# A change to a kernel

A Trainium2 kernel in Tile. Each change is traced through the code before it is run; then its result is given, and at the end why.

## The kernel

This version passes the check below.

~~~python
import math
from contextlib import ExitStack
import concourse.bass as bass
import concourse.tile as tile
from concourse import mybir
from concourse.masks import make_identity
from concourse._compat import with_exitstack
F16 = mybir.dt.float16
F32 = mybir.dt.float32
AF = mybir.ActivationFunctionType
ALU = mybir.AluOpType
AX = mybir.AxisListType
PSUM = bass.MemoryType.PSUM
DRAM = bass.MemoryType.DRAM
P = 128
XS = 1.0
WS = 256.0
KS = 64.0
QS = 16.0
PS = 4096.0
VS = 64.0
START = """
    load1 wkv x0 load0 x1 lw1 w1 load2 make0 a1 make2 proj0 load3 a1 a0 make1 norm0 a0 make3 turn0 lwq2
    proj1 load4 norm1 a1 a1 turn1 proj2 load5 a1 make4 a1 norm2 lwq0 a0 a0 proj3 make5 load7 norm3 a0
    turn2 wq0 turn3 proj4 a1 make7 a0 norm4 turn4 proj5 norm5 wq2 a1 a0 turn5 proj7 a0 norm7 turn7 make6
    qproj0 proj6 norm6 qproj1 qnorm0 qnorm1 turn6 qturn0 qturn1
"""
@with_exitstack
def tile_decoder(ctx: ExitStack, tc: tile.TileContext, x, cx, Wq1, bq1, Wk1, bk1, Wv1, bv1,
                 Wq, Wk, Wv, Wo, qnw, knw, rw, rb, eb, out):
    nc = tc.nc
    B, S, E = x.shape
    L = cx.shape[1]
    D1, H1 = Wq1.shape[1:]
    G1 = Wk1.shape[2]
    J1 = H1 // G1
    NC = E // P
    KVH = Wk.shape[1] // P
    G = Wq.shape[1] // Wk.shape[1]
    NQ = S // P
    NF = L // P
    REM = L - NF * P
    NT = NF + NQ + 1
    NPAIR = (NT + 1) // 2
    TL = NF // 2
    NEX = rw.shape[0]
    assert NF % 2 == 0 and NQ == 2 and 0 < REM < P and NC == 4 and G == 4 and NT == 15
    M1 = D1 * G1
    const = ctx.enter_context(tc.tile_pool(name="const", bufs=1))
    p1 = ctx.enter_context(tc.tile_pool(name="p1", bufs=1))
    p2 = ctx.enter_context(tc.tile_pool(name="p2", bufs=2))
    pst = ctx.enter_context(tc.tile_pool(name="pst", bufs=3))
    pkv = ctx.enter_context(tc.tile_pool(name="pkv", bufs=3))
    pS = ctx.enter_context(tc.tile_pool(name="pS", bufs=8))
    pP = ctx.enter_context(tc.tile_pool(name="pP", bufs=5))
    dr = ctx.enter_context(tc.tile_pool(name="dr", bufs=1, space=DRAM))
    psu = ctx.enter_context(tc.tile_pool(name="psu", bufs=6, space=PSUM))
    psm = ctx.enter_context(tc.tile_pool(name="psm", bufs=1, space=PSUM))
    psv = ctx.enter_context(tc.tile_pool(name="psv", bufs=1, space=PSUM))
    def tps(name):
        return psu.tile([P, 512], F32, tag="u", name=name)
    def split(dst_h, dst_l, src, scale, eng=None):
        nc.scalar.activation(dst_h, src, AF.Copy, scale=scale)
        if scale == 1.0:
            (eng or nc.vector).tensor_tensor(dst_l, src, dst_h, ALU.subtract)
        else:
            nc.vector.scalar_tensor_tensor(dst_l, src, scale, dst_h, ALU.mult, ALU.subtract)
    ident = const.tile([P, P], F32, name="ident")
    make_identity(nc, ident)
    lnps = const.tile([P, 1], F32, name="lnps")
    nc.gpsimd.memset(lnps, math.log(PS))
    mhalf = const.tile([P, 8], F32, name="mhalf")
    nc.gpsimd.memset(mhalf, -0.5)
    wb = const.tile([P, P], F32, name="wb")
    wb2 = p2.tile([P, P], F32, tag="kn", name="wb2", bufs=2)
    nc.sync.dma_start(out=wb, in_=qnw.rearrange("(o d) -> o d", o=1).broadcast_to([P, P]))
    nc.sync.dma_start(out=wb2, in_=knw.rearrange("(o d) -> o d", o=1).broadcast_to([P, P]))
    nc.vector.scalar_tensor_tensor(wb, wb, KS / math.sqrt(P), wb2, ALU.mult, ALU.mult)
    y = [[const.tile([P, E], F32, name=f"y_{b}_{i}") for i in range(NQ)] for b in range(B)]
    done = set()
    U = KVH * B
    def eng(k):
        return nc.gpsimd if k else nc.vector
    W1 = p1.tile([P, 2, NC, 3 * M1], F16, tag="w1", name="W1")
    b1 = p1.tile([P, 3 * M1], F32, tag="b1", name="b1")
    st = {}
    def prep1_load():
        for c in range(0, NC, 2):
            st[c] = pS.tile([P, 2, D1 * H1], F32, tag="S", name=f"w1q_{c}")
            nc.sync.dma_start(out=st[c], in_=Wq1[c * P:(c + 2) * P].rearrange("(c p) d h -> p c (d h)", p=P))
        st[-1] = pS.tile([P, 2, NC, M1], F32, tag="S", name="w1kv")
        nc.sync.dma_start(out=st[-1][:, 0], in_=Wk1.rearrange("(c p) d h -> p c (d h)", p=P))
        nc.sync.dma_start(out=st[-1][:, 1], in_=Wv1.rearrange("(c p) d h -> p c (d h)", p=P))
        st[-2] = bqt = p2.tile([P, D1 * H1], F32, tag="qn", name="bqt", bufs=1)
        nc.sync.dma_start(out=bqt, in_=bq1.rearrange("(o d) h -> o (d h)", o=1).broadcast_to([P, D1 * H1]))
        nc.sync.dma_start(out=b1[:, M1:2 * M1], in_=bk1.rearrange("(o d) h -> o (d h)", o=1).broadcast_to([P, M1]))
        nc.sync.dma_start(out=b1[:, 2 * M1:], in_=bv1.rearrange("(o d) h -> o (d h)", o=1).broadcast_to([P, M1]))
    def prep1():
        bqt = st[-2]
        done.add("w1")
        for c in range(0, NC, 2):
            wf = p2.tile([P, 2, M1], F32, tag="w1f", name=f"w1f_{c}", bufs=1)
            nc.vector.tensor_reduce(wf, st[c].rearrange("p c (m j) -> p c m j", j=J1), AX.X, ALU.add)
            split(W1[:, 0, c:c + 2, 0:M1], W1[:, 1, c:c + 2, 0:M1], wf, WS)
        for j in range(2):
            o = (1 + j) * M1
            split(W1[:, 0, :, o:o + M1], W1[:, 1, :, o:o + M1], st[-1][:, j], WS)
        nc.vector.tensor_reduce(b1[:, 0:M1], bqt.rearrange("p (m j) -> p m j", j=J1), AX.X, ALU.add)
    def layernorm(dst, src, name, eng=None):
        st = p2.tile([P, 6], F32, tag="bnst", name=f"bnst_{name}")
        nc.vector.bn_stats(st, src)
        mv = p2.tile([P, 2], F32, tag="bnmv", name=f"bnmv_{name}")
        nc.vector.bn_aggr(mv, st)
        nc.vector.tensor_scalar(mv[:, 1:2], mv[:, 1:2], 1e-5, None, ALU.add)
        rs = p2.tile([P, 1], F32, tag="bnrs", name=f"bnrs_{name}")
        nc.gpsimd.tensor_tensor(rs, mv[:, 1:2], mhalf[:, 0:1], ALU.pow)
        (eng or nc.vector).tensor_scalar(dst, src, mv[:, 0:1], rs, ALU.subtract, ALU.mult)
    def stage1(b, i):
        n = f"{b}_{i}"
        xt = p2.tile([P, E], F32, tag="xt", name=f"xt_{n}")
        nc.sync.dma_start(out=xt, in_=x[b, i * P:(i + 1) * P, :])
        yield
        tp = tps(f"x1tp_{n}")
        for c in range(NC):
            nc.tensor.transpose(tp[:, c * P:(c + 1) * P], xt[:, c * P:(c + 1) * P], ident)
        xT = p1.tile([P, 2, NC * P], F16, tag="xT", name=f"xT_{n}")
        split(xT[:, 0, :], xT[:, 1, :], tp, XS)
        yield
        assert "w1" in done
        ps = psu.tile([P, 512], F32, tag="u", name=f"p1_{n}")
        mm3(ps[:, :3 * M1], [(xT[:, 0, c * P:(c + 1) * P], xT[:, 1, c * P:(c + 1) * P],
                              W1[:, 0, c, :], W1[:, 1, c, :]) for c in range(NC)])
        if b == 0:
            big = pP.tile([P, 1024], F32, tag="P", name=f"big_{n}")
            qkv = big[:, 0:3 * M1].rearrange("p (a m) -> p a m", a=3)
        else:
            qkv = p1.tile([P, 3, M1], F32, tag="qkv", name=f"qkv_{n}")
        nc.vector.scalar_tensor_tensor(qkv.rearrange("p a m -> p (a m)"), ps[:, :3 * M1], 1.0 / (XS * WS), b1,
                                       ALU.mult, ALU.add)
        yield
        qv = qkv[:, 0, :].rearrange("p (d g) -> p d g", g=G1)
        kv = qkv[:, 1, :].rearrange("p (d g) -> p d g", g=G1)
        vv = qkv[:, 2, :].rearrange("p (e g) -> p g e", g=G1)
        DH = D1 // 2
        if b == 0:
            sc = big[:, 384:640].rearrange("p (d e) -> p d e", d=D1)
            ot = big[:, 640:768].rearrange("p (d g) -> p d g", d=D1)
            mx = big[:, 768:816].rearrange("p (a d) -> p a d", a=3)
        else:
            sc = p1.tile([P, D1, D1], F32, tag="sc", name=f"sc_{n}")
            mx = p1.tile([P, 3, D1], F32, tag="mx1", name=f"mx_{n}")
            ot = p1.tile([P, D1, G1], F32, tag="ot", name=f"ot_{n}")
        for k in range(2):
            dd = slice(k * DH, (k + 1) * DH)
            pr = pS.tile([P, DH, D1, G1], F32, tag="S", name=f"pr_{n}_{k}")
            sh = [P, DH, D1, G1]
            eng(b > 0 or k > 0).tensor_tensor(pr, qv[:, dd].unsqueeze(2).broadcast_to(sh), kv.unsqueeze(1).broadcast_to(sh), ALU.mult)
            nc.vector.tensor_reduce(sc[:, dd], pr, AX.X, ALU.add)
            yield
        nc.vector.tensor_reduce(mx[:, 0, :], sc, AX.X, ALU.max)
        nc.vector.tensor_tensor(sc, sc, mx[:, 0, :].unsqueeze(2).broadcast_to([P, D1, D1]), ALU.subtract)
        nc.scalar.activation(sc, sc, AF.Exp, scale=1.0 / math.sqrt(D1))
        nc.vector.tensor_reduce(mx[:, 1, :], sc, AX.X, ALU.add)
        nc.vector.reciprocal(mx[:, 2, :], mx[:, 1, :])
        yield
        for k in range(2):
            dd = slice(k * DH, (k + 1) * DH)
            pr = pS.tile([P, DH, G1, D1], F32, tag="S", name=f"pr2_{n}_{k}")
            sh = [P, DH, G1, D1]
            eng(b > 0 or k > 0).tensor_tensor(pr, sc[:, dd].unsqueeze(2).broadcast_to(sh), vv.unsqueeze(1).broadcast_to(sh), ALU.mult)
            nc.vector.tensor_reduce(ot[:, dd], pr, AX.X, ALU.add)
            yield
        nc.vector.tensor_tensor(ot, ot, mx[:, 2, :].unsqueeze(2).broadcast_to([P, D1, G1]), ALU.mult)
        nc.vector.tensor_tensor(xt.rearrange("p (m j) -> p m j", j=J1), xt.rearrange("p (m j) -> p m j", j=J1),
                                ot.rearrange("p d g -> p (d g)").unsqueeze(2).broadcast_to([P, M1, J1]), ALU.add)
        layernorm(y[b][i], xt, f"1_{n}")
        done.add(("x1", b, i))
        yield
    def mm3(dst, quads, start=True, stop=True, skip=False):
        n = len(quads)
        for k, (ah, al, bh, bl) in enumerate(quads):
            nc.tensor.matmul(dst, ah, bh, start=start and k == 0, stop=False, skip_group_check=skip)
            nc.tensor.matmul(dst, ah, bl, start=False, stop=False, skip_group_check=skip)
            nc.tensor.matmul(dst, al, bh, start=False, stop=stop and k == n - 1, skip_group_check=skip)
    Wt = {}
    def wprep_kv(h):
        s = pst.tile([P, NC, 2 * P], F32, tag="st", name=f"st_kv_{h}")
        nc.sync.dma_start(out=s[:, :, 0:P], in_=Wk[:, h * P:(h + 1) * P].rearrange("(c p) d -> p c d", p=P))
        nc.sync.dma_start(out=s[:, :, P:], in_=Wv[:, h * P:(h + 1) * P].rearrange("(c p) d -> p c d", p=P))
        w = Wt["kv", h] = p2.tile([P, 2, NC, 2 * P], F16, tag="wkv", name=f"wkv_{h}")
        split(w[:, 0], w[:, 1], s, WS)
    def wload_q(h, a):
        s = Wt["sq", h, a] = pst.tile([P, 2, G * P], F32, tag="st", name=f"st_q_{h}_{a}")
        nc.sync.dma_start(out=s, in_=Wq[a * P:(a + 2) * P, h * G * P:(h + 1) * G * P].rearrange("(c p) d -> p c d", p=P))
    def wprep_q(h, a):
        if ("sq", h, a) not in Wt:
            wload_q(h, a)
        if a == 0:
            Wt["q", h] = p1.tile([P, 2, NC, G * P], F16, tag="wq", name=f"wq_{h}")
        w, s = Wt["q", h], Wt["sq", h, a]
        split(w[:, 0, a:a + 2], w[:, 1, a:a + 2], s, WS)
    def wprep_o(h):
        w = p1.tile([P, 2, G, E], F16, tag="wo", name=f"wo_{h}")
        Wt["o", h] = w
        for a in range(0, G, 2):
            s = pst.tile([P, 2, E], F32, tag="st", name=f"st_o_{h}_{a}")
            r0 = (h * G + a) * P
            nc.sync.dma_start(out=s, in_=Wo[r0:r0 + 2 * P, :].rearrange("(c p) d -> p c d", p=P))
            split(w[:, 0, a:a + 2], w[:, 1, a:a + 2], s, WS)
    kvd = [[dr.tile([P, 2 * 2 * NC * P], F16, name=f"kvd_{b}_{p}") for p in range(NPAIR)] for b in range(B)]
    kvt = {}
    RW = 2 * NC * P
    def nk(t):
        return REM if t == NT - 1 else P
    def kview(tile_, t):
        o = (t % 2) * 2 * NC * P
        return tile_[:, o:o + 2 * NC * P].rearrange("p (l c k) -> p l c k", l=2, c=NC)[:, :, :, :nk(t)]
    def tiles_of(p):
        return [t for t in (2 * p, 2 * p + 1) if t < NT]
    src = {}
    def kv_load(u, p):
        h, b = divmod(u, B)
        if h > 0:
            kt = kvt[u, p] = pkv.tile([P, 2 * 2 * NC * P], F16, tag="kv", name=f"kv_{u}_{p}")
        w = RW if p == NPAIR - 1 else 2 * 2 * NC * P
        if h > 0:
            nc.sync.dma_start(out=kt[:, :w], in_=kvd[b][p][:, :w])
            return
        if p == TL:
            return
        s = (pS if u == 0 else pst).tile([P, 2, E], F32, tag="S" if u == 0 else "st", name=f"cst_{b}_{p}")
        src[b, p] = s
        if p == NPAIR - 1:
            nc.sync.dma_start(out=s[:REM, 0, :], in_=cx[b, NF * P:, :])
        else:
            nc.sync.dma_start(out=s, in_=cx[b, 2 * p * P:(2 * p + 2) * P, :].rearrange("(t p) e -> p t e", p=P))
    def kv_make(u, p):
        h, b = divmod(u, B)
        if h > 0:
            return
        kt = kvt[u, p] = pkv.tile([P, 2 * 2 * NC * P], F16, tag="kv", name=f"kv_{u}_{p}")
        assert p != TL or {("x1", b, 0), ("x1", b, 1)} <= done
        if u == 0 and p in (0, TL):
            for t in tiles_of(p):
                k = nk(t)
                tp = tps(f"kvtp_{b}_{t}")
                for c in range(NC):
                    sc = y[b][t - NF][:, c * P:(c + 1) * P] if p == TL else src[b, p][:k, t % 2, c * P:(c + 1) * P]
                    nc.tensor.transpose(tp[:, c * k:(c + 1) * k], sc, ident[:k, :k])
                v = kview(kt, t)
                split(v[:, 0], v[:, 1], tp[:, :NC * k].rearrange("p (c k) -> p c k", c=NC), XS)
        else:
            nat = (pP if u == 0 else p1).tile([P, 2, 2, E], F16, tag="P" if u == 0 else "nat", name=f"nat_{b}_{p}")
            n, k = len(tiles_of(p)), nk(2 * p)
            if k < P:
                nc.gpsimd.memset(nat[64:, 0], 0.0)
            for e, j in enumerate(range(n) if p == TL else (slice(0, n),)):
                sc = y[b][j] if p == TL else src[b, p][:k, j]
                split(nat[:k, j, 0], nat[:k, j, 1], sc, XS, eng(p == TL or u == 0))
            nc.sync.dma_start(out=kt[:, :n * 2 * NC * P].rearrange("p (a k) -> p a k", k=P),
                              in_=nat[:, :n].rearrange("p j l e -> p (j l e)"), transpose=True)
        w = RW if p == NPAIR - 1 else 2 * 2 * NC * P
        if KVH > 1:
            nc.sync.dma_start(out=kvd[b][p][:, :w], in_=kt[:, :w])
    KT, VT, QT = {}, {}, {}
    kns, qns = {}, {}
    PW = XS * WS
    kring = [const.tile([P, NT, 2, P], F16, name=f"KT_{i}") for i in range(2)]
    VR = 19
    vring = [(const.tile([P, 2, P + 2], F16, name=f"Vh_{i}"), const.tile([P, 2, P], F16, name=f"Vl_{i}")) for i in range(VR)]
    for i in range(VR):
        nc.gpsimd.memset(vring[i][0][:, :, P:P + 1], 1.0)
    vcount, vuse = [0], []
    def proj_new(u):
        KT[u] = kring[u % 2]
        QT[u] = p2.tile([P, NQ, 2, G, P], F16, tag="QT", name=f"QT_{u}")
    def kv_proj(u, p):
        h, b = divmod(u, B)
        wkv = Wt["kv", h]
        ts_ = tiles_of(p)
        n = len(ts_)
        k = nk(ts_[0])
        ps = psu.tile([P, 2, 2 * P], F32, tag="u", name=f"kvp_{u}_{p}")
        for j, t in enumerate(ts_):
            v = kview(kvt[u, p], t)
            mm3(ps[:k, j, :], [(v[:, 0, c], v[:, 1, c], wkv[:, 0, c], wkv[:, 1, c]) for c in range(NC)])
        ss = p2.tile([P, 2], F32, tag="kss", name=f"kss_{u}_{p}")
        kn = p2.tile([P, 2, P], F32, tag="kn", name=f"kn_{u}_{p}", bufs=2)
        for j in range(n):
            nc.scalar.activation(kn[:k, j, :], ps[:k, j, 0:P], AF.Square, accum_out=ss[:k, j:j + 1])
        rk = p2.tile([P, 2], F32, tag="krk", name=f"krk_{u}_{p}")
        nc.gpsimd.tensor_scalar(ss[:k, :n], ss[:k, :n], 1.0 / (P * QS * QS), 1e-6 * PW * PW / (QS * QS), ALU.mult, ALU.add)
        nc.gpsimd.tensor_tensor(rk[:k, :n], ss[:k, :n], mhalf[:k, :n], ALU.pow)
        if vcount[0] >= VR:
            assert ("pv", *vuse[vcount[0] - VR]) in done
        vuse.append((u, p))
        vh, vl = VT[u, p] = vring[vcount[0] % VR]
        vcount[0] += 1
        nc.scalar.activation(vh[:k, :n, 0:P], ps[:k, :n, P:], AF.Copy, scale=VS / PW)
        nc.vector.scalar_tensor_tensor(vl[:k, :n, :], ps[:k, :n, P:], VS / PW, vh[:k, :n, 0:P],
                                       ALU.mult, ALU.subtract)
        kns[u, p] = (kn, rk, ps)
    def kv_n(u, p):
        kn, rk, ps = kns.pop((u, p))
        ts_ = tiles_of(p)
        n, k = len(ts_), nk(ts_[0])
        kh = kns[u, p] = p2.tile([P, 2, 2, P], F16, tag="kh", name=f"kh_{u}_{p}", bufs=2)
        if k < P:
            nc.gpsimd.memset(kh[64:, 0], 0.0)
        for j in range(n):
            nc.scalar.activation(kh[:k, j, 0, :], ps[:k, j, 0:P], AF.Copy, scale=rk[:k, j:j + 1])
        for j in range(n):
            nc.vector.scalar_tensor_tensor(kh[:k, j, 1, :], ps[:k, j, 0:P], rk[:k, j:j + 1], kh[:k, j, 0, :],
                                           ALU.mult, ALU.subtract)
    def kv_tr(u, p):
        assert u < 2 or ("qk", 4 * u - 5, NPAIR - 1) in done
        done.add(("k", u, p))
        kh = kns.pop((u, p))
        ts_ = tiles_of(p)
        n, t0 = len(ts_), ts_[0]
        nc.sync.dma_start(out=KT[u][:, t0:t0 + n].rearrange("p j l k -> p (j l) k"),
                          in_=kh[:, :n].rearrange("p j l d -> p (j l d)"), transpose=True)
    def q_proj(u, i):
        h, b = divmod(u, B)
        wq = Wt["q", h]
        ps = psu.tile([P, G, P], F32, tag="u", name=f"qp_{u}_{i}")
        v = kview(kvt[u, TL], NF + i)
        mm3(ps.rearrange("p g d -> p (g d)"), [(v[:, 0, c], v[:, 1, c], wq[:, 0, c], wq[:, 1, c]) for c in range(NC)])
        ss = p2.tile([P, G], F32, tag="qss", name=f"qss_{u}_{i}")
        qn = p2.tile([P, G, P], F32, tag="qn", name=f"qn_{u}_{i}", bufs=1)
        for g in range(G):
            nc.scalar.activation(qn[:, g, :], ps[:, g, :], AF.Square, accum_out=ss[:, g:g + 1])
        rq = p2.tile([P, G], F32, tag="qrq", name=f"qrq_{u}_{i}")
        nc.gpsimd.tensor_scalar(ss, ss, 1.0 / P, 1e-6 * PW * PW, ALU.mult, ALU.add)
        nc.gpsimd.tensor_tensor(rq, ss, mhalf[:, :G], ALU.pow)
        qns[u, i] = (qn, rq, ps)
    def q_n(u, i):
        qn, rq, ps = qns[u, i]
        for g in range(G):
            nc.vector.scalar_tensor_tensor(qn[:, g, :], ps[:, g, :], rq[:, g:g + 1], wb, ALU.mult, ALU.mult)
    def q_tr(u, i):
        done.add(("q", u, i))
        qn = qns.pop((u, i))[0]
        qh = p2.tile([P, 2, G, P], F16, tag="qh", name=f"qh_{u}_{i}", bufs=1)
        nc.scalar.copy(qh[:, 0], qn)
        eng(u > 0).tensor_tensor(qh[:, 1], qn, qh[:, 0], ALU.subtract)
        nc.sync.dma_start(out=QT[u][:, i].rearrange("p l g k -> p (l g) k"), in_=qh.rearrange("p l g d -> p (l g d)"), transpose=True)
    CH = 4
    NCH = (NT + CH - 1) // CH
    Sc, Pc, Mx, Mb, Acc, Ont, OT = {}, {}, {}, {}, {}, {}, {}
    ES = 1.0 / (KS * QS)
    def qk(n, p):
        u, g = divmod(n, G)
        assert {("k", u, p), ("q", u, 0), ("q", u, 1)} <= done
        done.add(("qk", n, p))
        ts_ = tiles_of(p)
        m = len(ts_)
        ps = psu.tile([P, 2, S], F32, tag="u", name=f"s_{n}_{p}")
        kt, qt = KT[u], QT[u]
        for j, t in enumerate(ts_):
            mm3(ps[:, j, :].rearrange("p (i k) -> p i k", i=NQ), [(kt[:, t, 0], kt[:, t, 1], qt[:, :, 0, g], qt[:, :, 1, g])])
        c, o = divmod(2 * p, CH)
        if o == 0:
            Sc[n, c] = pS.tile([P, CH, S], F32, tag="S", name=f"S_{n}_{c}")
        sv = Sc[n, c][:, o:o + m, :]
        nc.scalar.copy(sv, ps[:, :m, :])
        if p == 0:
            Mx[n] = p2.tile([P, 2, S], F32, tag="M", name=f"M_{n}")
        elif p == 1:
            nc.vector.tensor_tensor(Mx[n], ps, Sc[n, 0][:, 0:2, :], ALU.max)
        elif m == 2:
            nc.vector.tensor_tensor(Mx[n], ps, Mx[n], ALU.max)
        else:
            k = nk(NT - 1)
            nc.vector.tensor_tensor(Mx[n][:k, 0, :], ps[:k, 0, :], Mx[n][:k, 0, :], ALU.max)
    def qmax(n):
        M = Mx.pop(n)
        m = p2.tile([P, S], F32, tag="M1", name=f"M1_{n}")
        nc.vector.tensor_reduce(m, M.rearrange("p t q -> p q t"), AX.X, ALU.max)
        Mb[n] = m
    def qmax_t(n):
        m = Mb[n]
        mt = psm.tile([P, 2, NQ, P], F32, tag="m", name=f"mt_{n}")
        for i in range(NQ):
            nc.tensor.transpose(mt[:, 0, i, :], m[:, i * P:(i + 1) * P], ident)
        mq = p2.tile([P, NQ], F32, tag="mq", name=f"mq_{n}")
        nc.vector.tensor_reduce(mq, mt[:, 0], AX.X, ALU.max)
        Mb[n] = mt, mq
    def qmax_b(n):
        mt, mq = Mb[n]
        for i in range(NQ):
            nc.tensor.transpose(mt[:, 1, i, :], mq[:, i:i + 1].broadcast_to([P, P]), ident)
        Mb[n] = mt[:, 1].rearrange("p i q -> p (i q)")
    def soft(n, c):
        s = Sc.pop((n, c))
        m = min(CH, NT - c * CH)
        sv = s[:, :m, :]
        nc.vector.tensor_tensor(sv, sv, Mb[n].unsqueeze(1).broadcast_to([P, m, S]), ALU.subtract)
        pt = pP.tile([P, 2, CH, S], F16, tag="P", name=f"P_{n}_{c}")
        Pc[n, c] = pt
        nc.scalar.activation(pt[:, 0, :m, :], sv, AF.Exp, bias=lnps, scale=ES)
        nc.scalar.activation(sv, sv, AF.Exp, bias=lnps, scale=ES)
        nc.gpsimd.tensor_tensor(pt[:, 1, :m, :], sv, pt[:, 0, :m, :], ALU.subtract)
    def pv(n, t):
        u, g = divmod(n, G)
        vh, vl = VT[u, t // 2]
        if g == G - 1 and t == tiles_of(t // 2)[-1]:
            done.add(("pv", u, t // 2))
        v1, v0 = vh[:, t % 2, 0:P + 1], vl[:, t % 2, :]
        c, o = divmod(t, CH)
        pt = Pc[n, c]
        if t == 0:
            Acc[n] = psv.tile([P, 2, 2 * P], F32, tag="v", name=f"o_{n}")
        k = nk(t)
        for i in range(NQ):
            a = Acc[n][:, i, :]
            ph = pt[:k, 0, o, i * P:(i + 1) * P]
            pl = pt[:k, 1, o, i * P:(i + 1) * P]
            nc.tensor.matmul(a[:, :P + 1], ph, v1[:k], start=t == 0 and i == 0, stop=False, skip_group_check=True)
            nc.tensor.matmul(a[:, :P], ph, v0[:k], start=False, stop=False, skip_group_check=True)
            nc.tensor.matmul(a[:, :P + 1], pl, v1[:k], start=False, stop=t == NT - 1 and i == NQ - 1,
                             skip_group_check=True)
    def oevac(n):
        u, g = divmod(n, G)
        a = Acc.pop(n)
        rl = p2.tile([P, NQ], F32, tag="rl", name=f"rl_{n}")
        nc.vector.reciprocal(rl, a[:, :, P])
        if u == U - 1:
            o = Ont[n] = p2.tile([P, NQ, P], F32, tag="kn", name=f"on_{n}", bufs=2)
            nc.vector.tensor_tensor(o, a[:, :, :P], rl.unsqueeze(2).broadcast_to([P, NQ, P]), ALU.mult)
            return
        oh = Ont[n] = p2.tile([P, 2, NQ, P], F16, tag="oh", name=f"oh_{n}", bufs=2)
        for i in range(NQ):
            nc.scalar.activation(oh[:, 0, i], a[:, i, :P], AF.Copy, scale=rl[:, i:i + 1])
        for i in range(NQ):
            nc.vector.scalar_tensor_tensor(oh[:, 1, i], a[:, i, :P], rl[:, i:i + 1], oh[:, 0, i], ALU.mult, ALU.subtract)
    def o_tr(n):
        u, g = divmod(n, G)
        o = Ont.pop(n)
        d = OT[n] = p2.tile([P, 2, S], F16, tag="OT", name=f"OT_{n}", bufs=6)
        if u == U - 1:
            tp = tps(f"otp_{n}")
            for i in range(NQ):
                nc.tensor.transpose(tp[:, i * P:(i + 1) * P], o[:, i, :], ident)
            nc.scalar.copy(d[:, 0, :], tp[:, :S])
            nc.vector.tensor_tensor(d[:, 1, :], tp[:, :S], d[:, 0, :], ALU.subtract)
            return
        nc.sync.dma_start(out=d.rearrange("p l (i k) -> p (l i) k", i=NQ), in_=o.rearrange("p l i d -> p (l i d)"), transpose=True)
    wps = {}
    def wout(u, i, g0, g1):
        h, b = divmod(u, B)
        wo = Wt["o", h]
        d = [OT[4 * u + g] for g in range(g0, g1)]
        if g0 == 0:
            wps[u, i] = tps(f"wo_{u}_{i}")
        ps = wps[u, i]
        mm3(ps, [(d[g - g0][:, 0, i * P:(i + 1) * P], d[g - g0][:, 1, i * P:(i + 1) * P], wo[:, 0, g], wo[:, 1, g])
                 for g in range(g0, g1)], start=g0 == 0, stop=g1 == G)
        if g1 < G:
            return
        nc.vector.scalar_tensor_tensor(y[b][i], ps, 1.0 / (VS * WS), y[b][i], ALU.mult, ALU.add)
        if h == KVH - 1:
            done.add(("y", b, i))
    X3 = {}
    def prep3():
        X3["rw"] = rwT = p1.tile([P, NC, NEX], F32, tag="b1", name="rwT")
        X3["rb"] = rbb = p1.tile([P, NEX], F32, tag="rbb", name="rbb")
        X3["eb"] = ebt = p1.tile([NEX, E], F32, tag="w1", name="ebt")
        nc.sync.dma_start(out=rbb, in_=rb.rearrange("(o e) -> o e", o=1).broadcast_to([P, NEX]))
        nc.sync.dma_start(out=ebt, in_=eb)
        r = p2.tile([NEX, E], F32, tag="xt", name="rw_in")
        nc.sync.dma_start(out=r, in_=rw)
        tp = tps("rwtp")
        for c in range(NC):
            nc.tensor.transpose(tp[:, c * NEX:(c + 1) * NEX], r[:, c * P:(c + 1) * P], ident[:NEX, :NEX])
        nc.vector.tensor_copy(rwT.rearrange("p c e -> p (c e)"), tp[:, :NC * NEX])
    def stage3(b, i):
        n = f"{b}_{i}"
        assert ("y", b, i) in done
        x2 = p2.tile([P, E], F32, tag="xt", name=f"x2_{n}")
        layernorm(x2, y[b][i], f"2_{n}")
        tp = tps(f"x2tp_{n}")
        for c in range(NC):
            nc.tensor.transpose(tp[:, c * P:(c + 1) * P], x2[:, c * P:(c + 1) * P], ident)
        xT = p1.tile([P, NC, P], F32, tag="xT", name=f"x2T_{n}")
        nc.scalar.copy(xT.rearrange("p c k -> p (c k)"), tp)
        yield
        lp = tps(f"lg_{n}")
        for c in range(NC):
            nc.tensor.matmul(lp[:, :NEX], xT[:, c, :], X3["rw"][:, c, :], start=c == 0, stop=c == NC - 1)
        w = p1.tile([P, 2, NEX], F32, tag="ew", name=f"ew_{n}", bufs=2)
        v = p1.tile([P, 16], F32, tag="ev", name=f"ev_{n}", bufs=2)
        nc.vector.tensor_tensor(w[:, 0], lp[:, :NEX], X3["rb"], ALU.add)
        nc.vector.tensor_reduce(v[:, 8:9], w[:, 0], AX.X, ALU.max, negate=True)
        nc.scalar.activation(w[:, 0], w[:, 0], AF.Exp, bias=v[:, 8:9], accum_out=v[:, 9:10])
        nc.vector.reciprocal(v[:, 10:11], v[:, 9:10])
        nc.vector.tensor_scalar(w[:, 0], w[:, 0], v[:, 10:11], None, ALU.mult)
        nc.vector.max(v[:, 0:8], w[:, 0])
        nc.vector.match_replace(w[:, 1], v[:, 0:8], w[:, 0], 0.0)
        nc.vector.tensor_tensor(w[:, 1], w[:, 0], w[:, 1], ALU.subtract)
        nc.vector.tensor_reduce(v[:, 11:12], v[:, 0:8], AX.X, ALU.add)
        nc.vector.tensor_scalar(v[:, 12:13], v[:, 11:12], 1.0, None, ALU.add)
        yield
        wp = tps(f"wt_{n}")
        nc.tensor.transpose(wp[:NEX, :P], w[:, 1], ident)
        wT = p1.tile([NEX, P], F32, tag="ewT", name=f"ewT_{n}", bufs=2)
        nc.vector.tensor_copy(wT, wp[:NEX, :P])
        bp = tps(f"bm_{n}")
        nc.tensor.matmul(bp, wT, X3["eb"], start=True, stop=True)
        nc.vector.scalar_tensor_tensor(x2, x2, v[:, 12:13], bp, ALU.mult, ALU.add)
        layernorm(x2, x2, f"3_{n}")
        nc.sync.dma_start(out=out[b, i * P:(i + 1) * P, :], in_=x2)
        yield
    x0 = [stage1(0, i) for i in range(NQ)]
    first = dict(x0=lambda: next(x0[0]), x1=lambda: next(x0[1]), lw1=prep1_load, w1=prep1,
                 wkv=lambda: wprep_kv(0))
    for i in range(NQ):
        first[f"a{i}"] = lambda i=i: next(x0[i], None)
        first[f"lwq{2 * i}"] = lambda i=i: wload_q(0, 2 * i)
        first[f"wq{2 * i}"] = lambda i=i: wprep_q(0, 2 * i)
        for k, f in (("qproj", q_proj), ("qnorm", q_n), ("qturn", q_tr)):
            first[f"{k}{i}"] = lambda f=f, i=i: f(0, i)
    for p in range(NPAIR):
        for k, f in (("load", kv_load), ("make", kv_make), ("proj", kv_proj), ("norm", kv_n), ("turn", kv_tr)):
            first[f"{k}{p}"] = lambda f=f, p=p: f(0, p)
    proj_new(0)
    for k in START.split():
        first[k]()
    work = []
    def at(pos, f, *a):
        work.append((pos, len(work), lambda: f(*a)))
    def spread(lo, hi, gen, parts):
        for k in range(parts):
            at(lo + (hi - lo) * k / parts, next, gen, None)
    MAXT, MAXB, EXP, EXPS = 0.07, 0.16, 0.26, 0.2
    PV, OUT = 2.05, 3.37
    WOUT = OUT + 4.03
    at(2.7, wprep_o, 0)
    at(4 * (U - B) + 3, prep3)
    for b in range(1, B):
        for i in range(NQ):
            lo = 4 * (b - 1) - 3 + 1.6 * i
            spread(lo, lo + 1.6, stage1(b, i), 9)
    for h in range(1, KVH):
        at(4 * B * h - 7, wprep_kv, h)
        at(4 * B * h - 6, wprep_q, h, 0)
        at(4 * B * h - 6, wprep_q, h, 2)
        at(4 * B * h + OUT + 0.58, wprep_o, h)
    for u in range(U):
        h, b = divmod(u, B)
        if u > 0:
            t0 = 4 * (u - 1)
            at(t0 - 0.01, proj_new, u)
            steps = [("kv", p) for p in range(NPAIR) if p != TL]
            z = 5 if h == 0 else 1
            steps[z:z] = [("kv", TL), ("q", 0), ("q", 1)]
            step = 3.8 / len(steps)
            for k, (what, v) in enumerate(steps):
                pos = t0 + step * k
                norm, turn = min(pos + 0.8 * step, 4 * u - 0.006), min(pos + 1.6 * step, 4 * u - 0.005)
                if what == "kv":
                    at(pos - 3 * step, kv_load, u, v)
                    at(pos - 0.8 * step if h == 0 else pos, kv_make, u, v)
                    at(pos, kv_proj, u, v)
                    at(norm, kv_n, u, v)
                    at(turn, kv_tr, u, v)
                else:
                    at(pos, q_proj, u, v)
                    at(norm, q_n, u, v)
                    at(turn, q_tr, u, v)
        for g in range(G):
            n = 4 * u + g
            for p in range(NPAIR):
                at(n + p / NPAIR + 0.001, qk, n, p)
            at(n + 1.0, qmax, n)
            at(n + 1.0 + MAXT, qmax_t, n)
            at(n + 1.0 + MAXB, qmax_b, n)
            for c in range(NCH):
                at(n + 1.0 + EXP + EXPS * c, soft, n, c)
            for t in range(NT):
                at(n + PV + t / NT, pv, n, t)
            at(n + PV + 1.02, oevac, n)
            at(n + OUT, o_tr, n)
        for i in range(NQ):
            if u == U - 1:
                at(4 * u + OUT + 2.03 + 0.02 + 0.1 * i, wout, u, i, 0, G - 1)
                at(4 * u + OUT + 3.03 + 0.01 * i, wout, u, i, G - 1, G)
            else:
                at(4 * u + WOUT + 0.5 * i, wout, u, i, 0, G)
            if h == KVH - 1:
                lo = 4 * u + WOUT + 0.55 + 0.1 * i - 1.5 * (u == U - 1)
                spread(lo, lo + 1, stage3(b, i), 4)
    for _, _, f in sorted(work, key=lambda w: w[:2]):
        f()
_INS = ['x', 'ctx_4096', 'L0_attn_Wq', 'L0_attn_bq', 'L0_attn_Wk', 'L0_attn_bk', 'L0_attn_Wv', 'L0_attn_bv',
        'L0_xattn_Wq', 'L0_xattn_Wk', 'L0_xattn_Wv', 'L0_xattn_Wo', 'L0_xattn_q_norm_w', 'L0_xattn_k_norm_w',
        'L0_ffn_router_weight', 'L0_ffn_router_bias', 'L0_ffn_expert_bias']
def kernel(**inputs):
    import numpy as _np
    import concourse.bacc as _bacc
    import concourse.tile as _tile
    from concourse import mybir as _mybir
    from concourse.bass_utils import run_bass_kernel_spmd as _run
    nc = _bacc.Bacc("TRN2", target_bir_lowering=False, num_devices=1)
    arrays, args = {}, []
    for name in _INS:
        a = _np.ascontiguousarray(inputs[name])
        arrays[f"in_{name}_dram"] = a
        args.append(nc.dram_tensor(f"in_{name}_dram", a.shape, _mybir.dt.from_np(a.dtype), kind="ExternalInput").ap())
    outs = [(inputs["x"].shape, "float32")]
    for i, (shape, dtype) in enumerate(outs):
        dt = _mybir.dt.from_np(_np.dtype(dtype))
        args.append(nc.dram_tensor(f"out_{i}_dram", shape, dt, kind="ExternalOutput").ap())
    with _tile.TileContext(nc, schedule_with_timeline_sim=True) as tc:
        tile_decoder(tc, *args)
    r = _run(nc, [arrays], core_ids=[0])
    return r.results[0]["out_0_dram"]
~~~

## The check

Each version is built for the chip and then run in the instruction-level simulator with its race detector on. The run must end, and the outputs must be finite and agree with the reference within bounds. A version can fail by a data race, a semaphore race, a deadlock, NaN or inf, wrong values, a read of memory that it has not written, or a refusal by the build. The simulator fills memory that was never written with NaN and refuses most reads of bytes that still belong to an earlier tile. Tile gives a tile its slot at its first write; tiles of one tag take their slots in the order in which the code first writes them, while other ready work may be reordered; a deadlock over slots is found when the kernel is built.

## Change 1, to the kernel above

~~~diff
--- before.py
+++ after.py
@@ -79,6 +79,9 @@
     y = [[const.tile([P, E], F32, name=f"y_{b}_{i}") for i in range(NQ)] for b in range(B)]
     done = set()
     U = KVH * B
+    HB = 2
+    units = [(h, b) for b in range(B) for h in range(HB)] + [(h, b) for h in range(HB, KVH) for b in range(B)]
+    fresh = HB * B
     def eng(k):
         return nc.gpsimd if k else nc.vector
     W1 = p1.tile([P, 2, NC, 3 * M1], F16, tag="w1", name="W1")
@@ -154,7 +157,7 @@
             dd = slice(k * DH, (k + 1) * DH)
             pr = pS.tile([P, DH, D1, G1], F32, tag="S", name=f"pr_{n}_{k}")
             sh = [P, DH, D1, G1]
-            eng(b > 0 or k > 0).tensor_tensor(pr, qv[:, dd].unsqueeze(2).broadcast_to(sh), kv.unsqueeze(1).broadcast_to(sh), ALU.mult)
+            eng(b > 0).tensor_tensor(pr, qv[:, dd].unsqueeze(2).broadcast_to(sh), kv.unsqueeze(1).broadcast_to(sh), ALU.mult)
             nc.vector.tensor_reduce(sc[:, dd], pr, AX.X, ALU.add)
             yield
         nc.vector.tensor_reduce(mx[:, 0, :], sc, AX.X, ALU.max)
@@ -167,7 +170,7 @@
             dd = slice(k * DH, (k + 1) * DH)
             pr = pS.tile([P, DH, G1, D1], F32, tag="S", name=f"pr2_{n}_{k}")
             sh = [P, DH, G1, D1]
-            eng(b > 0 or k > 0).tensor_tensor(pr, sc[:, dd].unsqueeze(2).broadcast_to(sh), vv.unsqueeze(1).broadcast_to(sh), ALU.mult)
+            eng(b > 0).tensor_tensor(pr, sc[:, dd].unsqueeze(2).broadcast_to(sh), vv.unsqueeze(1).broadcast_to(sh), ALU.mult)
             nc.vector.tensor_reduce(ot[:, dd], pr, AX.X, ALU.add)
             yield
         nc.vector.tensor_tensor(ot, ot, mx[:, 2, :].unsqueeze(2).broadcast_to([P, D1, G1]), ALU.mult)
@@ -189,6 +192,15 @@
         nc.sync.dma_start(out=s[:, :, P:], in_=Wv[:, h * P:(h + 1) * P].rearrange("(c p) d -> p c d", p=P))
         w = Wt["kv", h] = p2.tile([P, 2, NC, 2 * P], F16, tag="wkv", name=f"wkv_{h}")
         split(w[:, 0], w[:, 1], s, WS)
+    wd = {(k, h): dr.tile([P, 2 * NC * G * P], F16, name=f"w{k}d_{h}") for k in "qo" for h in range(HB)}
+    def wflat(w):
+        return w.rearrange("p l c d -> p (l c d)")
+    def wsave(k, h):
+        if h < HB:
+            nc.sync.dma_start(out=wd[k, h], in_=wflat(Wt[k, h]))
+    def wback(k, h):
+        w = Wt[k, h] = p1.tile([P, 2, NC, G * P], F16, tag=f"w{k}", name=f"w{k}_{h}_back")
+        nc.sync.dma_start(out=wflat(w), in_=wd[k, h])
     def wload_q(h, a):
         s = Wt["sq", h, a] = pst.tile([P, 2, G * P], F32, tag="st", name=f"st_q_{h}_{a}")
         nc.sync.dma_start(out=s, in_=Wq[a * P:(a + 2) * P, h * G * P:(h + 1) * G * P].rearrange("(c p) d -> p c d", p=P))
@@ -196,9 +208,12 @@
         if ("sq", h, a) not in Wt:
             wload_q(h, a)
         if a == 0:
-            Wt["q", h] = p1.tile([P, 2, NC, G * P], F16, tag="wq", name=f"wq_{h}")
-        w, s = Wt["q", h], Wt["sq", h, a]
+            Wt["new q", h] = p1.tile([P, 2, NC, G * P], F16, tag="wq", name=f"wq_{h}")
+        w, s = Wt["new q", h], Wt["sq", h, a]
         split(w[:, 0, a:a + 2], w[:, 1, a:a + 2], s, WS)
+        if {k for k in (0, 2) if ("sq", h, k) in Wt} == {0, 2} and a == 2:
+            Wt["q", h] = w
+            wsave("q", h)
     def wprep_o(h):
         w = p1.tile([P, 2, G, E], F16, tag="wo", name=f"wo_{h}")
         Wt["o", h] = w
@@ -207,6 +222,7 @@
             r0 = (h * G + a) * P
             nc.sync.dma_start(out=s, in_=Wo[r0:r0 + 2 * P, :].rearrange("(c p) d -> p c d", p=P))
             split(w[:, 0, a:a + 2], w[:, 1, a:a + 2], s, WS)
+        wsave("o", h)
     kvd = [[dr.tile([P, 2 * 2 * NC * P], F16, name=f"kvd_{b}_{p}") for p in range(NPAIR)] for b in range(B)]
     kvt = {}
     RW = 2 * NC * P
@@ -218,29 +234,22 @@
     def tiles_of(p):
         return [t for t in (2 * p, 2 * p + 1) if t < NT]
     src = {}
-    def kv_load(u, p):
-        h, b = divmod(u, B)
-        if h > 0:
-            kt = kvt[u, p] = pkv.tile([P, 2 * 2 * NC * P], F16, tag="kv", name=f"kv_{u}_{p}")
-        w = RW if p == NPAIR - 1 else 2 * 2 * NC * P
-        if h > 0:
-            nc.sync.dma_start(out=kt[:, :w], in_=kvd[b][p][:, :w])
-            return
+    def width(p):
+        return RW if p == NPAIR - 1 else 2 * RW
+    def src_load(b, p):
         if p == TL:
             return
-        s = (pS if u == 0 else pst).tile([P, 2, E], F32, tag="S" if u == 0 else "st", name=f"cst_{b}_{p}")
+        s = (pS if b == 0 else pst).tile([P, 2, E], F32, tag="S" if b == 0 else "st", name=f"cst_{b}_{p}")
         src[b, p] = s
         if p == NPAIR - 1:
             nc.sync.dma_start(out=s[:REM, 0, :], in_=cx[b, NF * P:, :])
         else:
             nc.sync.dma_start(out=s, in_=cx[b, 2 * p * P:(2 * p + 2) * P, :].rearrange("(t p) e -> p t e", p=P))
-    def kv_make(u, p):
-        h, b = divmod(u, B)
-        if h > 0:
-            return
-        kt = kvt[u, p] = pkv.tile([P, 2 * 2 * NC * P], F16, tag="kv", name=f"kv_{u}_{p}")
+    def kv_make(b, p):
+        kt = pkv.tile([P, 2 * RW], F16, tag="kv", name=f"kvm_{b}_{p}")
         assert p != TL or {("x1", b, 0), ("x1", b, 1)} <= done
-        if u == 0 and p in (0, TL):
+        if b == 0:
+            kvt[0, p] = kt
             for t in tiles_of(p):
                 k = nk(t)
                 tp = tps(f"kvtp_{b}_{t}")
@@ -250,18 +259,20 @@
                 v = kview(kt, t)
                 split(v[:, 0], v[:, 1], tp[:, :NC * k].rearrange("p (c k) -> p c k", c=NC), XS)
         else:
-            nat = (pP if u == 0 else p1).tile([P, 2, 2, E], F16, tag="P" if u == 0 else "nat", name=f"nat_{b}_{p}")
+            nat = p1.tile([P, 2, 2, E], F16, tag="nat", name=f"nat_{b}_{p}")
             n, k = len(tiles_of(p)), nk(2 * p)
             if k < P:
                 nc.gpsimd.memset(nat[64:, 0], 0.0)
             for e, j in enumerate(range(n) if p == TL else (slice(0, n),)):
                 sc = y[b][j] if p == TL else src[b, p][:k, j]
-                split(nat[:k, j, 0], nat[:k, j, 1], sc, XS, eng(p == TL or u == 0))
-            nc.sync.dma_start(out=kt[:, :n * 2 * NC * P].rearrange("p (a k) -> p a k", k=P),
+                split(nat[:k, j, 0], nat[:k, j, 1], sc, XS, eng(p == TL))
+            nc.sync.dma_start(out=kt[:, :n * RW].rearrange("p (a k) -> p a k", k=P),
                               in_=nat[:, :n].rearrange("p j l e -> p (j l e)"), transpose=True)
-        w = RW if p == NPAIR - 1 else 2 * 2 * NC * P
-        if KVH > 1:
-            nc.sync.dma_start(out=kvd[b][p][:, :w], in_=kt[:, :w])
+        nc.sync.dma_start(out=kvd[b][p][:, :width(p)], in_=kt[:, :width(p)])
+    def kv_load(u, p):
+        b = units[u][1]
+        kt = kvt[u, p] = pkv.tile([P, 2 * RW], F16, tag="kv", name=f"kv_{u}_{p}")
+        nc.sync.dma_start(out=kt[:, :width(p)], in_=kvd[b][p][:, :width(p)])
     KT, VT, QT = {}, {}, {}
     kns, qns = {}, {}
     PW = XS * WS
@@ -275,7 +286,7 @@
         KT[u] = kring[u % 2]
         QT[u] = p2.tile([P, NQ, 2, G, P], F16, tag="QT", name=f"QT_{u}")
     def kv_proj(u, p):
-        h, b = divmod(u, B)
+        h, b = units[u]
         wkv = Wt["kv", h]
         ts_ = tiles_of(p)
         n = len(ts_)
@@ -321,7 +332,7 @@
         nc.sync.dma_start(out=KT[u][:, t0:t0 + n].rearrange("p j l k -> p (j l) k"),
                           in_=kh[:, :n].rearrange("p j l d -> p (j l d)"), transpose=True)
     def q_proj(u, i):
-        h, b = divmod(u, B)
+        h, b = units[u]
         wq = Wt["q", h]
         ps = psu.tile([P, G, P], F32, tag="u", name=f"qp_{u}_{i}")
         v = kview(kvt[u, TL], NF + i)
@@ -448,7 +459,7 @@
         nc.sync.dma_start(out=d.rearrange("p l (i k) -> p (l i) k", i=NQ), in_=o.rearrange("p l i d -> p (l i d)"), transpose=True)
     wps = {}
     def wout(u, i, g0, g1):
-        h, b = divmod(u, B)
+        h, b = units[u]
         wo = Wt["o", h]
         d = [OT[4 * u + g] for g in range(g0, g1)]
         if g0 == 0:
@@ -521,7 +532,7 @@
         for k, f in (("qproj", q_proj), ("qnorm", q_n), ("qturn", q_tr)):
             first[f"{k}{i}"] = lambda f=f, i=i: f(0, i)
     for p in range(NPAIR):
-        for k, f in (("load", kv_load), ("make", kv_make), ("proj", kv_proj), ("norm", kv_n), ("turn", kv_tr)):
+        for k, f in (("load", src_load), ("make", kv_make), ("proj", kv_proj), ("norm", kv_n), ("turn", kv_tr)):
             first[f"{k}{p}"] = lambda f=f, p=p: f(0, p)
     proj_new(0)
     for k in START.split():
@@ -535,24 +546,45 @@
     MAXT, MAXB, EXP, EXPS = 0.07, 0.16, 0.26, 0.2
     PV, OUT = 2.05, 3.37
     WOUT = OUT + 4.03
+    at(-0.6, wprep_kv, 1)
     at(2.7, wprep_o, 0)
     at(4 * (U - B) + 3, prep3)
     for b in range(1, B):
+        t0 = 4 * (HB * b - 1)
+        lo = max(t0 - 6, -1)
         for i in range(NQ):
-            lo = 4 * (b - 1) - 3 + 1.6 * i
-            spread(lo, lo + 1.6, stage1(b, i), 9)
-    for h in range(1, KVH):
-        at(4 * B * h - 7, wprep_kv, h)
-        at(4 * B * h - 6, wprep_q, h, 0)
-        at(4 * B * h - 6, wprep_q, h, 2)
-        at(4 * B * h + OUT + 0.58, wprep_o, h)
+            w = (t0 + 0.1 - lo) / NQ
+            spread(lo + w * i, lo + w * (i + 1), stage1(b, i), 9)
+        new = [p for p in range(NPAIR) if p != TL]
+        lo = max(t0 - 6, -0.5)
+        for k, p in enumerate(new):
+            pos = lo + (t0 - 1.5 + 0.38 * 6 - lo) * k / len(new)
+            at(pos - 0.6, src_load, b, p)
+            at(pos, kv_make, b, p)
+        at(t0 + 0.2, kv_make, b, TL)
+    for u in range(1, U):
+        h = units[u][0]
+        if h == units[u - 1][0]:
+            continue
+        last_q = 4 * (u - 2) + (3.0 if u < 3 or units[u - 1][0] == 0 else 1.6)
+        last_o = 4 * (u - 1) + WOUT + 0.56
+        if u < fresh and u >= HB:
+            at(last_q, wback, "q", h)
+            at(last_o, wback, "o", h)
+        else:
+            if h >= HB or u > 1:
+                at(4 * u - 7, wprep_kv, h)
+            q = 4 * u - 6 if u > 1 else -0.3
+            at(q, wprep_q, h, 0)
+            at(q, wprep_q, h, 2)
+            at(last_o, wprep_o, h)
     for u in range(U):
-        h, b = divmod(u, B)
+        h, b = units[u]
         if u > 0:
             t0 = 4 * (u - 1)
             at(t0 - 0.01, proj_new, u)
             steps = [("kv", p) for p in range(NPAIR) if p != TL]
-            z = 5 if h == 0 else 1
+            z = 5 if h == 0 or u == 1 else 1
             steps[z:z] = [("kv", TL), ("q", 0), ("q", 1)]
             step = 3.8 / len(steps)
             for k, (what, v) in enumerate(steps):
@@ -560,7 +592,6 @@
                 norm, turn = min(pos + 0.8 * step, 4 * u - 0.006), min(pos + 1.6 * step, 4 * u - 0.005)
                 if what == "kv":
                     at(pos - 3 * step, kv_load, u, v)
-                    at(pos - 0.8 * step if h == 0 else pos, kv_make, u, v)
                     at(pos, kv_proj, u, v)
                     at(norm, kv_n, u, v)
                     at(turn, kv_tr, u, v)
~~~

### Trace

1. The hunks in order.
 - `HB = 2`, `units`, `fresh`: a new unit order that alternates heads 0 and 1 within a batch.
 - `eng(b > 0)` twice: the b=0 products `pr` (tag "S") move wholly to VectorE.
 - `wd`, `wflat`, `wsave`, `wback`: DRAM copies of wq and wo for h < 2, reloaded into tags "wq" and "wo".
 - `wprep_q`: key "new q", published after a == 2; `wprep_o` saves.
 - `src_load`, `kv_make(b, p)`, `kv_load(u, p)`: all b=0 pairs go through PE transposes (tag "u", tag "kv"); b>0 keeps `nat` and the DMA transpose; every pair is stored to `kvd`; units u>0 reload it.
 - `kv_proj`, `q_proj`, `wout`: h, b from `units`.
 - START uses `src_load`; the schedule positions change; the per-unit `kv_make` call is removed.

2. Shapes. NT = 15 and NQ = 2 give NF = 12, TL = 6, NPAIR = 8. Pair 7 holds only t = 14, with `nk(14) = REM`, 0 < REM < 128. RW = 2·4·128 = 1024 columns. B and KVH are not printed; the loops below take B = 2, where the units begin (0,0), (1,0), (0,1), (1,1).

3. Are the weights ready under their names? In START the order is lwq2, lwq0, wq0, wq2. `wprep_q(0,0)` creates "new q"; `wprep_q(0,2)` meets the set test with a == 2 and publishes `Wt["q", 0]` before qproj0. Head 1: `wprep_kv(1)` at -0.6 before `kv_proj(1,0)` at 0; `wprep_q(1,·)` at -0.3 before `q_proj(1,0)` at 0.38·6 = 2.28. `wback("q",0)` at 3.0 follows `q_proj(1,1)` at 2.66 and precedes `q_proj(2,0)` at 6.28. `wback("q",1)` at 7.0 follows 6.66. For wo: wout(0) at 7.4 and 7.9, `wprep_o(1)` at 7.96, wout(1) at 11.4 and 11.9, `wback("o",0)` at 11.96, wout(2) at 15.4. The flattened sizes agree: 2·4·512 both for wq and for wo. Closed.

4. Does the V ring's assertion hold? Unit 2 now has z = 5. Its k-th projection has vcount 16+k; k = 3 at 4 + 0.38·3 = 5.14 needs ("pv",0,0), which is set at 5.05 + 1/15 = 5.117. k = 4 at 5.52 needs pair 1, set at 5.25. k = 5 at 5.9 needs pair 2, set at 5.383. Unit 3 with z = 1: k = 3 at 9.9 needs (1,0), set at 9.117. The margin is thin, but the assertion holds. `kv_tr(2, ·)` asks for qk(3,7), issued at 3.876, before 4.6.

5. Is `kvd[1][p]` stored before unit 2 loads it? Makes for b=1 lie at -0.5 + 0.754k: p4 at 2.52, p5 at 3.27, p7 at 4.03, TL at 4.2. Loads for u = 2 lie at pos - 1.14: p0 at 2.86, p3 at 4.0, p4 at 4.38, TL at 4.76, p5 at 5.9, p7 at 6.28. Every store precedes its load in code, and Tile tracks the dependency. Stage 1 for b=1 ends by 4.1, ahead of the assertion for TL at 4.2.

6. Can the three "kv" slots deadlock? First writes run load(1,0), load(1,1), make(1,0), load(1,2), and so on. A make tile is freed by its own store; a load tile is freed by its projection. A tight point is TL, p5 and p7 of unit 1 held when make(1,4) comes at 2.52. TL is freed by `q_proj(1,1)`, which needs wq_1 and a "u" slot and no make. Later, load(2,3) and make(1,7) wait on projections (2,0) and (2,1), which depend on neither. In "st", src(1,p) is freed by its make, and the weight staging tiles by their splits. In START, make3 waits on proj0, which precedes it. In "S", at most six score tiles are held at once, and the `pr` tiles are freed by their own reductions. No cycle appears.

7. The b=0 path of `kv_make`, first trip p = 0: both tiles have k = 128. For c = 0..3 the transposes fill 512 columns of `tp`, and `split` writes `kview(kt, t)`, all 1024 columns of each t. The store of `width(0)` = 2048 columns reads only written bytes. The middle trip p = 3 is the same, as is TL, whose sources are `y[0][0]` and `y[0][1]`.

8. Last trip, p = 7: k = REM. The transposes give `[P, REM]` per c, packed at `c * k`. The destination is `kview`, which ends in `[:, :, :, :nk(t)]`, so in each of the eight (l, c) blocks of 128 columns only the first REM are written. Does anything write the other 128 - REM? The memset `nat[64:, 0]` lies in the else branch, which b=0 no longer reaches. Before the change only p in (0, TL) took the PE branch, and both have full tiles; p = 7 went through `nat` and the DMA transpose, which wrote all 1024 columns. No remaining line fills the gaps.

9. Does anything read the gaps? After the branch, `nc.sync.dma_start(out=kvd[b][p][:, :width(p)], in_=kt[:, :width(p)])` with `width(7) = RW = 1024` reads columns 0..1023 contiguously, the gaps included. `kvm_0_7` is the seventh "kv" tile in a pool of three slots (make order 0, 2, 1, 3, 4, 5, 7, 6), so the gap bytes were last written by an earlier b=0 tile. The DMA source therefore includes bytes this tile never wrote, in a slot that held another tile. A dependency wait cannot cure that, since there is no writer to wait for.

10. Would the values matter? `kv_proj` reads through `kview`, trimmed to REM, so arithmetic in unit 1 would not use the gaps. The read by the store remains, and the check refuses it. It happens in START at make7, before the main schedule.

11. Remaining places, briefly. For b=1, p = 7, the memset covers rows 64 and up, the split covers rows below REM, and the DMA transpose writes all 1024 columns; with REM at least 64 that store is clean. The PE transposes read fp32 and write fp32 PSUM, and SBUF gets only the split results, so operands are legal. `kn`, `kh` and the "P" tags gain no user. DMA transposes stay on the SP queue, so the two-stream corruption the Trainium skill describes on its DMA page does not arise.

12. Weighing: weights, ring assertions, reload order and slots all close. The single certain fault is the full-width store of pair 7 for b=0: only REM of every 128 columns belong to the tile, whatever the schedule. The forecast is a refused read of stale or unwritten SBUF bytes in the simulator, at the `kvd[0][7]` store.

Verdict before the run: it reads memory that it has not written, or goes out of bounds (chance of passing: 4 in 100).

### Result

The version read memory that it had not written, or went out of bounds.

~~~text
RuntimeError: Attempt to read data for sbuf tensor kvm_0_7_626 (id: 117) accessed memory that's potentially conflicting with
  - kvm_0_3_382 (line 249, id: 87)
~~~

## Trying a fix

Steps 8 and 9 found this: `kvm_0_7` is the reader and `kvm_0_3`, three "kv" allocations earlier in a three-slot pool, owns the leftover gap bytes. The patch must give each gap a writer before the store and the later reload read all 1024 columns of pair 7.

~~~diff
--- before.py
+++ after.py
@@ -251,4 +251,6 @@
         if b == 0:
             kvt[0, p] = kt
+            if p == NPAIR - 1:
+                nc.gpsimd.memset(kt[:, :RW], 0.0)
             for t in tiles_of(p):
                 k = nk(t)
~~~

The memset writes all RW columns of pair 7 before the two splits overwrite the first REM of each block, so the full store and unit 1's reload read only written bytes. It becomes the tile's first write, in the same place of the "kv" order, and waits for pair 3's release, which does not depend on pair 7. No space is added. The main risk is a later fault in the new schedule that the early stop hid. Chance of passing: 77 in 100.

The patched version passed the check.

The pass confirms the read is cured; no chip ran it. Zeroing all RW columns makes `split` wait for more than the gaps need. "The patch must give each gap a writer" is false: trimming store and reload with `kview` would serve. "The two splits" is one `split` call with two writes. `nat[64:, 0]` and `kh[64:, 0]` still need REM ≥ 64, which the assert does not ensure.

## Why change 1 failed

The rule is the check's own: it refuses most reads of bytes that still belong to an earlier tile, this store's among them, even where later arithmetic trims those bytes away.

The passing kernel had the same full-width store. There pair 7 went through `nat`, whose DMA transpose wrote all 1024 columns.

By the code a chip would lose nothing (not run): the stale columns go to `kvd[0][7]` and back through `kv_load`, but `kv_proj` reads through `kview`, which trims them. Only the checker objects, so on a chip the patch's memset would change no output; it gives the copied columns a writer, which is what the check asks for.

The trace in hindsight. The forecast was right. Step 9 decided it, by setting the contiguous 1024-column store against the REM columns that step 8 found written in each block. The times of steps 3 to 5 that carry the margins recount: 0.38·6 = 2.28, 5.28/7 = 0.754, and 5.117 before 5.14.

Step 2 assumed B = 2, which is not printed; the fault does not depend on it. Step 11's "With REM at least 64" rests on an unprinted REM. The patched version's pass settles, for the simulator, the open doubts on reloads.

To carry over. When a change sends a partial last tile through a different producer, compare the columns that producer writes with the columns a full-width copy afterwards reads, even if later arithmetic trims them.
